# A change to a kernel

A Trainium2 kernel in raw Bass. Each change is traced through the code before it is run; then its result is given, and at the end why.

## The inputs

From the reference program:

~~~python
kernel_name = 'mk_prb_d1_jaxref_r4_6976b7'
~~~

The reference program's inputs, by name, type and shape:

~~~text
L0_attn_x: float32 [4, 2048, 256]
L0_attn_Wq: float32 [256, 1024]
L0_attn_Wk: float32 [256, 1024]
L0_attn_Wv: float32 [256, 512]
L0_attn_conv_q: float32 [1024, 4]
L0_attn_conv_k: float32 [1024, 4]
L0_attn_conv_v: float32 [512, 4]
L0_attn_Wb: float32 [256, 8]
L0_attn_Wa: float32 [256, 8]
L0_attn_A_log: float32 [8]
L0_attn_dt_bias: float32 [8]
L0_attn_Wg: float32 [256, 512]
L0_attn_norm_w: float32 [64]
L0_attn_Wo: float32 [512, 256]
L0_ffn_Wg: float32 [256, 8]
L0_ffn_W1: float32 [8, 256, 512]
L0_ffn_b1: float32 [8, 512]
L0_ffn_W2: float32 [8, 512, 256]
L0_ffn_b2: float32 [8, 256]
~~~

## The kernel

This version passes the check below. Parts that the changes do not touch are left out, as marked.

~~~python
from contextlib import ExitStack
import concourse.bass as bass
from concourse import mybir
ALU = mybir.AluOpType
ACT = mybir.ActivationFunctionType
F32 = mybir.dt.float32
BF16 = mybir.dt.bfloat16
I32 = mybir.dt.int32
AX_X = mybir.AxisListType.X
P = 128
GROUP = 4
GT = GROUP * P
D = 256
DC = D // P
# ... lines 15 to 17 left out
H = 8
DK = 128
DV = 64
TAPS = 4
QKV = 2 * H + H * DV // P
VC = H * DV // P
SMALL = E + 2 * H
NEG = -30000.0
# ... lines 26 to 28 left out
LANES = 4
CT = P // LANES
LT = GROUP * CT
NSTAT = 4 + LANES
WIDE = 128
def bc(ap, axis, n):
    ap = ap.unsqueeze(axis)
    shape = list(ap.shape)
    shape[axis] = n
    return ap.to_broadcast(shape)
def col(t, i):
    return t[:, bass.ds(i, 1)]
def build(nc, x, Wq, Wk, Wv, cq, ck, cv, Wb, Wa, A_log, dt_bias, Wg, norm_w, Wo, Wr, W1, b1, W2, b2, out):
    B, T, _ = x.shape
    N = B * T
    NT = N // P
    NG = N // GT
    MT = 2 * NT + E
    xf = x.rearrange("b t d -> (b t) d")
    of = out.rearrange("b t d -> (b t) d")
    xn_d = nc.dram_tensor("xn_rows", [N, D], F32, kind="Internal").ap()
# ... lines 50 to 52 left out
    yg_d = nc.dram_tensor("expert_out", [MT * P, D], F32, kind="Internal").ap()
    stat_d = nc.dram_tensor("token_stats", [P, NT, NSTAT, H], F32, kind="Internal").ap()
    dims = (B, T, N, NT, NG, MT)
    with ExitStack() as ctx:
        def sb(name, shape, dt=F32):
            return ctx.enter_context(nc.sbuf_tensor(name, shape, dt))
        keep = {
            "ident": sb("ident", [P, P]), "tri_q": sb("tri_q", [P, CT]), "tri_gt": sb("tri_gt", [P, P]),
# ... lines 61 to 66 left out
        attention_params = {
            "wqkv": sb("att_wqkv", [P, DC, QKV * P]), "wg": sb("att_wg", [P, DC, H * DV]), "wo": sb("att_wo", [P, VC, D]),
            "cw": sb("att_cw", [P, QKV, TAPS]), "nw": sb("att_nw", [P, 1]),
            "loaded": ctx.enter_context(nc.semaphore("att_params")),
        }
        attention_sources = (
            [(attention_params["wqkv"][:, :, a * P:b * P], w.rearrange("(c p) n -> p c n", p=P)) for a, b, w in
             ((0, H, Wk), (H, H + VC, Wv), (H + VC, QKV, Wq))]
            + [(attention_params["cw"][:, a:b, :], w.rearrange("(c p) k -> p c k", p=P)) for a, b, w in
               ((0, H, ck), (H, H + VC, cv), (H + VC, QKV, cq))]
            + [(attention_params["wg"][:, :, :], Wg.rearrange("(c p) n -> p c n", p=P)),
               (attention_params["wo"][:, :, :], Wo.rearrange("(c p) n -> p c n", p=P)),
               (attention_params["nw"][0:DV, :], norm_w.rearrange("(n a) -> n a", a=1)),
               (attention_params["nw"][DV:P, :], norm_w.rearrange("(n a) -> n a", a=1))])
        with ExitStack() as expert_ctx:
            def load(name, shape, source):
                return (expert_ctx.enter_context(nc.sbuf_tensor("moe_" + name, shape, F32)), source,
                        expert_ctx.enter_context(nc.semaphore("moe_loaded_" + name)))
            expert_params = (
                load("w1", [P, E, DC, HID], W1.rearrange("e (c p) n -> p e c n", p=P)),
                load("w2", [P, E, HC, D], W2.rearrange("e (c p) n -> p e c n", p=P)),
                load("b1r", [E * HC, P], b1.rearrange("e (c p) -> (e c) p", p=P)),
                load("b2b", [P, E, D], b2.rearrange("(o e) n -> o e n", o=1).to_broadcast([P, E, D])),
# ... lines 90 to 93 left out
def norm_and_route(nc, keep, dims, xf, Wr, Wb, Wa, A_log, dt_bias, xn_d, xnT_d, ids_d, stat_d, expert_params):
    B, T, N, NT, NG, MT = dims
    ident, tri_q, tri_gt, ones = keep["ident"], keep["tri_q"], keep["tri_gt"], keep["ones"]
    slot, wtop, tile_expert, tile_row = keep["slot"], keep["wtop"], keep["tile_expert"], keep["tile_row"]
    NI = NG // 2
    TI = 2 * GROUP
    CHOOSE, PLACE = 12, 6
    with ExitStack() as ctx:
        def sb(name, shape, dt=F32):
            return ctx.enter_context(nc.sbuf_tensor("route_" + name, shape, dt))
        def sem(name):
            return ctx.enter_context(nc.semaphore("route_" + name))
# ... lines 106 to 109 left out
        x_in = sb("x_in", [P, 2, GROUP, D])
        xn = sb("xn", [P, 2, GROUP, D])
# ... lines 112 to 145 left out
        x_v = xf.rearrange("(l g a t) d -> l g t a d", l=LANES, a=GROUP, t=CT)
        xn_v = xn_d.rearrange("(g a p) d -> g p a d", a=GROUP, p=P)
        NCONST = 15 + 2 * (LANES - 1) + LANES
        counts = {}
        @block.sync
        def _(sp):
            sp.dma_start(w_small[:, :, 0:E], Wr.rearrange("(c p) e -> p c e", p=P)).then_inc(params, 16)
            sp.dma_start(w_small[:, :, E:E + H], Wb.rearrange("(c p) e -> p c e", p=P)).then_inc(params, 16)
            sp.dma_start(w_small[:, :, E + H:SMALL], Wa.rearrange("(c p) e -> p c e", p=P)).then_inc(params, 16)
            sp.dma_start(alog[:, :], A_log.rearrange("(a h) -> a h", a=1).to_broadcast([P, H])).then_inc(params, 16)
            sp.dma_start(dtb[:, :], dt_bias.rearrange("(a h) -> a h", a=1).to_broadcast([P, H])).then_inc(params, 16)
            with sp.Fori(0, NG // 2) as i:
                for par in range(2):
                    g = 2 * i + par
                    sp.wait_ge(xn_made, 4 * g + 4)
                    for l in range(LANES):
                        sp.dma_start(x_in[CT * l:CT * l + CT, par], x_v[l, bass.ds(g, 1)].rearrange("o t a d -> (o t) a d")).then_inc(x_loaded[par], 16)
        @block.gpsimd
        def _(pool):
# ... lines 165 to 187 left out
            for l in range(LANES):
                r = slice(CT * l, CT * l + CT)
                if l + 1 < LANES:
                    pool.memset(tri_le[r, CT * l + CT:P], 0.0).then_inc(consts, 1)
                if l:
                    pool.memset(tri_gt[r, 0:CT * l], 0.0).then_inc(consts, 1)
                pool.tensor_copy(tri_q[r, :], tri_le[r, r]).then_inc(consts, 1)
# ... lines 195 to 222 left out
        def _(dve):
# ... lines 224 to 227 left out
            def normalise(i, par):
                g = 2 * i + par
                dve.wait_ge(x_loaded[par], 16 * LANES * i + 16 * LANES)
# ... lines 231 to 237 left out
                nc.vector.tensor_scalar(var_eps[:, par], mv[:, par, :, 1], LN_EPS, None, ALU.add).then_inc(ve_done, 1)
            def scale(i, par):
# ... lines 240 to 246 left out
                V.tensor_scalar(sharp[:, :], sharp[:, :], -0.5, 1.5, ALU.mult, ALU.add).then_inc(rstd_done, 1)
# ... lines 248 to 265 left out
            rw = bc(rank_w[:, :], 1, TI)
            def choose_two(i):
# ... lines 268 to 275 left out
                for hot, top, source in ((first_hot, top1, logit), (second_hot, top2, others[:, :, :])):
# ... lines 277 to 279 left out
                    link(V.tensor_tensor(marked[:, :, :], source, bc(best, 2, E), op=ALU.is_equal))
                    link(V.tensor_tensor(marked[:, :, :], marked[:, :, :], rw, op=ALU.mult))
                    link(V.tensor_reduce(pick[:, :], marked[:, :, :], op=ALU.max, axis=AX_X))
                    link(V.tensor_tensor(mine, marked[:, :, :], bc(pick[:, :], 2, E), op=ALU.is_equal))
                    if hot is first_hot:
                        link(V.scalar_tensor_tensor(out=others[:, :, :], in0=mine, scalar=-3.0e38, in1=logit, op0=ALU.mult, op1=ALU.add))
                link(V.tensor_tensor(picked[:, :, :], first_hot[:, bass.ds(TI * i, TI), :], second_hot[:, bass.ds(TI * i, TI), :], op=ALU.add))
                assert n[0] == CHOOSE
            def place_two(i):
# ... lines 289 to 294 left out
                link(V.tensor_tensor(place[:, :, :], psR[:, 0, 0:TI * E].rearrange("p (t e) -> p t e", e=E), bc(taken[:, :], 1, TI), op=ALU.add))
                link(V.tensor_tensor(taken[:, :], psR[:, 1, 0:E], taken[:, :], op=ALU.add))
# ... lines 297 to 300 left out
                for k, work in enumerate((marked, others)):
                    V.tensor_reduce(spot[:, these, k], work[:, :, :], op=ALU.add, axis=AX_X).then_inc(placed, 1)
# ... lines 303 to 337 left out
            link(V.tensor_scalar(beyond[:, :], taken[:, :], part[:, 0:1], None, ALU.add))
# ... lines 339 to 342 left out
            link(V.tensor_scalar(tot[:, :], tot[:, :], float(P - 1), None, ALU.add))
# ... lines 344 to 347 left out
            link(V.tensor_tensor_scan(out=end[:, :], data0=tiles_f[:, :], data1=zer8[:, :], initial=0.0, op0=ALU.add, op1=ALU.add))
            link(V.tensor_scalar(room[:, :], tiles_f[:, :], -float(P), float(N + P), ALU.mult, ALU.add))
            link(V.tensor_tensor(jcmp[0:1, :, :], bc(jt[0:1, :], 2, E), bc(end[0:1, :], 1, MT), op=ALU.is_ge))
            link(V.tensor_reduce(jsum[0:1, :], jcmp[0:1, :, :], op=ALU.add, axis=AX_X))
            link(V.tensor_scalar(jsum[0:1, :], jsum[0:1, :], float(E - 1), None, ALU.min))
            link(V.tensor_copy(tile_expert[0:1, :], jsum[0:1, :]))
            link(V.tensor_tensor(jrow[0:1, :, :], jcmp[0:1, :, :], bc(room[0:1, :], 1, MT), op=ALU.mult))
            link(V.tensor_reduce(jsum[0:1, :], jrow[0:1, :, 0:E - 1], op=ALU.add, axis=AX_X))
            link(V.scalar_tensor_tensor(out=jsum[0:1, :], in0=jt[0:1, :], scalar=float(P), in1=jsum[0:1, :], op0=ALU.mult, op1=ALU.add))
            link(V.tensor_scalar(jcmp[0:1, :, 0], jcmp[0:1, :, E - 1], -1.0, 1.0, ALU.mult, ALU.add))
# ... lines 358 to 361 left out
            for k, hot in enumerate((first_hot, second_hot)):
                link(V.tensor_tensor(big[k][:, :, :], hot[:, :, :], bc(base[:, :], 1, NT), op=ALU.mult))
                link(V.tensor_reduce(r1[k][:, :], big[k][:, :, :], op=ALU.add, axis=AX_X))
                link(V.tensor_tensor(r1[k][:, :], spot[:, :, k], r1[k][:, :], op=ALU.add))
                link(V.tensor_copy(slot[:, :, k], r1[k][:, :]))
            dve.wait_ge(a_step, 1)
            link(V.tensor_scalar(total[:, :], second[:, :], 1.0, None, ALU.add))
# ... lines 369 to 372 left out
            link(V.tensor_tensor(a_in[:, :, :], lg[:, :, E + H:SMALL], bc(dtb[:, :], 1, NT), op=ALU.add))
# ... lines 374 to 377 left out
            link(V.tensor_scalar(s[:, :, :], u[:, :, :], 2.0, None, ALU.add))
# ... lines 379 to 381 left out
            link(V.tensor_scalar(acc[:, :, :], s2[:, :, :], 1.0 / 17, 1.0 / 15, ALU.mult, ALU.add))
            for k in (13, 11, 9, 7, 5, 3, 1):
                link(V.tensor_tensor(acc[:, :, :], acc[:, :, :], s2[:, :, :], op=ALU.mult))
                link(V.tensor_scalar(acc[:, :, :], acc[:, :, :], 1.0 / k, None, ALU.add))
            link(V.tensor_tensor(acc[:, :, :], acc[:, :, :], s[:, :, :], op=ALU.mult))
            link(V.tensor_scalar(a_in[:, :, :], a_in[:, :, :], 0.0, None, ALU.max))
            link(V.scalar_tensor_tensor(out=acc[:, :, :], in0=acc[:, :, :], scalar=2.0, in1=a_in[:, :, :], op0=ALU.mult, op1=ALU.add))
            link(V.scalar_tensor_tensor(out=stat[:, :, 1, :], in0=acc[:, :, :], scalar=-1.0, in1=bc(expa[:, :], 1, NT), op0=ALU.mult, op1=ALU.mult))
            g_at = n[0]
            link(V.tensor_scalar(pos[:, :, :], pos[:, :, :], 1.0, None, ALU.add))
# ... lines 392 to 396 left out
        def _(act):
# ... lines 398 to 401 left out
            def store(i, par, more):
# ... lines 403 to 407 left out
                nc.scalar.activation(xnT[:, par, 0], psT[:, par, 0], ACT.Copy).then_inc(xnT_done, 1)
                if more:
# ... lines 410 to 426 left out
            for k in range(2 + LANES):
# ... lines 428 to 431 left out
            act.wait_ge(a_step, 6 + LANES)
            act.dma_start(stat_d, stat[:, :, :, :]).then_inc(stat_stored, 16)
            act.wait_ge(stat_stored, 16)
            for par in range(2):
                act.wait_ge(rows_stored[par], 8 * NG + 16)
            for par in range(2):
                act.wait_ge(cols_stored[par], 8 * NG + 16)
        @block.tensor
        def _(pe):
# ... lines 441 to 447 left out
            def columns_logits(i, par):
# ... lines 449 to 451 left out
                for c in range(DC):
                    for a in range(GROUP):
                        last = nc.tensor.transpose(psT[:, par, c, :].rearrange("p (l a t) -> p a l t", l=LANES, a=GROUP)[:, a],
# ... lines 455 to 458 left out
                for a in range(GROUP):
                    for c in range(DC):
                        for l in range(LANES):
                            last = nc.tensor.matmul(psL[CT * l:CT * l + CT, par, a * SMALL:(a + 1) * SMALL],
                                                    xnT[:, par, c, LT * l + CT * a:LT * l + CT * a + CT],
                                                    w_small[:, c, :], start=(c == 0), stop=(c == DC - 1), tile_position=(0, CT * l))
# ... lines 465 to 484 left out
            for l, dst in enumerate((psL[:, 0], psL[:, 1], psT[:, 0, 0], psT[:, 0, 1])):
                r = slice(CT * l, CT * l + CT)
                nc.tensor.matmul(dst[:, 0:NT * H], ones[r, :], stat[r, :, 1, :], start=True, stop=True, tile_position=(CT * l, 0)).then_inc(mm_step, 1)
def experts(nc, keep, dims, expert_params, xn_d, ids_d, yg_d, attention_sources, attention_loaded):
    B, T, N, NT, NG, MT = dims
    ident, tile_expert, tile_row = keep["ident"], keep["tile_expert"], keep["tile_row"]
    last_row = E * (N + P) - P
    with ExitStack() as ctx:
        def sb(name, shape, dt=F32):
            return ctx.enter_context(nc.sbuf_tensor("moe_" + name, shape, dt))
        def pair(name):
            return [ctx.enter_context(nc.psum_tensor(f"moe_{name}{i}", [P, 512], F32)) for i in range(2)]
        def sem(name):
            return ctx.enter_context(nc.semaphore("moe_" + name))
        (w1, _, w1_loaded), (w2, _, w2_loaded), (b1r, _, b1_loaded), (b2b, _, b2_loaded) = expert_params
        ids = sb("ids", [P, 2, 16], I32)
        xt = sb("xt", [P, 2, D]); xT = sb("xT", [P, 2, DC, P])
        b1T = sb("b1T", [P, E * HC])
        w1s = sb("w1s", [P, 2, DC, HID]); hT = sb("hT", [P, 2, HC, P]); y = sb("y", [P, 2, D])
# ... lines 504 to 531 left out
        def _(sp):
            def load_ids(q, par):
                sp.dma_start(ids[:, par], ids_d[tile_slots(sp, 2 * q + par), 0:16]).then_inc(ids_loaded[par], 16)
            for par in range(2):
                load_ids(0, par)
            for tile, source in attention_sources:
                sp.dma_start(tile, source).then_inc(attention_loaded, 16)
            with sp.Fori(1, MT // 2) as q:
                for par in range(2):
                    sp.wait_ge(x_loaded[par], 16 * q)
# ... lines 542 to 567 left out
        def _(act):
# ... lines 569 to 571 left out
            nc.scalar.activation(b1T[:, :], psY[1][:, 0:E * HC], ACT.Copy).then_inc(b1_kept, 1)
            act.wait_ge(b1_kept, 1)
            def step(cur, nxt, prev):
                if nxt:
# ... lines 576 to 579 left out
                    nc.scalar.activation(xT[:, par], psX[par][:, 0:D].rearrange("p (c n) -> p c n", c=DC), ACT.Copy).then_inc(xT_done, 1)
# ... lines 581 to 591 left out
        def _(dve):
# ... lines 593 to 596 left out
            def step(cur, nxt, prev):
# ... lines 598 to 603 left out
                if prev:
# ... lines 605 to 610 left out
                    nc.vector.tensor_tensor(y[:, par], psY[par][:, 0:D], b2b[:, bass.ds(e, 1), :].rearrange("p o n -> p (o n)"), op=ALU.add).then_inc(y_done, 1)
            steps(dve, step)
        @block.tensor
        def _(pe):
# ... lines 615 to 622 left out
            def step(cur, nxt, prev):
# ... lines 624 to 642 left out
                if prev:
# ... lines 644 to 648 left out
                    for c in range(HC):
                        last = nc.tensor.matmul(psY[par][:, 0:D], hT[:, par, c], w2[:, bass.ds(e, 1), c].rearrange("p o n -> p (o n)"),
# ... lines 651 to 654 left out
def attention(nc, keep, dims, loaded_params, NPARAM, xf, xnT_d, yg_d, stat_d, of):
    B, T, N, NT, NG, MT = dims
    ident, tri_q, tri_gt = keep["ident"], keep["tri_q"], keep["tri_gt"]
    U = GROUP * H
    HU = U // 2
    PAIRS = QKV // 2
    KP = H // 2
    VP = VC // 2
    INVERT = 9 + 2 * 30
    HV = H * DV
    DONE = 16 * LANES
    assert U == 32 and CT == 32 and B == LANES and T == NG * LT
    with ExitStack() as ctx:
# ... lines 668 to 679 stand in the diff
        nk = sb("nk", [P, U]); knorm = sb("knorm", [P, U])
        nq_rows = sb("nq_rows", [P, GROUP, CT]); nq = sb("nq", [P, GROUP, CT])
        qg = sb("qg", [P, 2, H, CT])
# ... lines 683 to 693 stand in the diff
        pS = ctx.enter_context(nc.psum_tensor("att_psS", [P, 2, 512], F32))
        pD, pE = pS[:, 0], pS[:, 1]
        norm_bank = pB[:, 1, 0:P]
        names = {
            "tensor": "proj_ready gate_ready norms_mm dexp_ready kk_ready qk_ready vtr_ready ktok_ready "
                      "ks_ready s_read w_ready aw_ready sup_ready otr_ready wo_ready",
            "scalar": "tap3_done tails_done silu_done sq_ready gate_done dec_done ktok_done w_spread t2_done oT_done",
            "vector": "tap taps_done norm_read nq_done nk_done kk_used qk_used vr_done elim "
                      "ks_scaled r_done o_sum s_half s_done ss_done o2_done o3_done acc1_done acc2_done fin_done",
# ... lines 703 to 711 left out
        masks = ctx.enter_context(nc.semaphore("att_masks"))
# ... lines 713 to 716 left out
        def wait(eng, name, count):
            if not isinstance(count, int) or count + CREDIT > 0:
                eng.wait_ge(s[name], count + CREDIT)
# ... lines 720 to 735 left out
        def by_lane(ap):
            return ap.rearrange("p (l t) -> p l t", l=LANES)
        def pair_by_lane(ap):
            return ap.rearrange("p h (l t) -> p h l t", l=LANES)
        def lane_rows(l):
            return slice(CT * l, CT * l + CT)
        def lane_cols(l, c):
            return slice(P * c + CT * l, P * c + CT * l + CT)
        def chunk_cols(c):
            return slice(P * c, P * c + P)
        def xt_cols(l, c):
            return slice(LT * l + CT * c, LT * l + CT * c + CT)
        def heads(ap):
            return ap.rearrange("p (h v) -> p h v", h=H)
        def token_bank(c):
            return pE if c % 2 else pD
        def gate_bank(c):
# ... lines 753 to 758 stand in the diff
            first()
            for m in range(NG - 1):
                scan(m, m % 2, m + 1)
            scan(NG - 1, 1, None)
        x_v = xf.rearrange("(l g a t) d -> l g t a d", l=LANES, a=GROUP, t=CT)
        out_v = of.rearrange("(l n t) d -> l n t d", l=LANES, t=CT)
        @block.sync
        def _(sp):
            def load_columns(m):
                wait(sp, "proj_ready", PAIRS * m)
                wait(sp, "gate_ready", GROUP * m)
                sp.dma_start(xt[:, :, :], xnT_d[:, :, bass.ds(m * GT, GT)]).then_inc(xt_loaded, 16)
            def load_stats(m, par):
                wait(sp, "ktok_done", 2 * GROUP * (m - 1))
                wait(sp, "t2_done", GROUP * (m - 1))
                wait(sp, "ks_scaled", GROUP * (m - 1))
                wait(sp, "sd_done", GROUP * (m - 1))
                sp.dma_start(mst[:, par], stat_d[:, bass.ds(m * GROUP, GROUP), :, :]).then_inc(mst_loaded, 16)
            def load_rows(m):
                wait(sp, "fin_done", GROUP * m)
                for q in out_stored:
                    sp.wait_ge(q, 2 * DONE * m + DONE)
# ... lines 781 to 787 stand in the diff
                load_columns(0)
                load_stats(0, 0)
            def scan(m, par, f):
                load_rows(m)
# ... lines 792 to 798 stand in the diff
                sp.wait_ge(q, 2 * DONE * NG + DONE)
        @block.tensor
        def _(pe):
            credits(pe, "tensor")
            pe.wait_ge(params, 16 * NPARAM)
            MM, TR = nc.tensor.matmul, nc.tensor.transpose
            def project(m, j):
# ... lines 806 to 810 left out
                elif j == KP:
# ... lines 812 to 815 left out
                    wait(pe, "oT_done", GROUP * m - 1)
                elif j == KP + 1:
                    wait(pe, "kk_used", 2 * m + 2)
                else:
                    wait(pe, "taps_done", PAIRS * m + j - 1)
                for h in range(2):
                    for c in range(DC):
                        last = MM(pair_bank(m, j)[:, h, :], wqkv[:, c, (2 * j + h) * P:(2 * j + h + 1) * P], xt[:, c, :], start=(c == 0), stop=(c == DC - 1))
                last.then_inc(s["proj_ready"], 1)
            def project_gate(m, c):
# ... lines 826 to 832 stand in the diff
                    wait(pe, "gate_done", GROUP * m + 3)
                for d in range(DC):
                    for l in range(LANES):
                        last = MM(gate_bank(c)[lane_rows(l), :], xt[:, d, xt_cols(l, c)], wg[:, d, :], start=(d == 0), stop=(d == DC - 1),
                                  tile_position=(0, CT * l))
                last.then_inc(s["gate_ready"], 1)
            def norms(m, i):
# ... lines 840 to 842 left out
                for h in (2 * i, 2 * i + 1):
                    for l in range(LANES):
                        last = MM(norm_bank[lane_rows(l), :], sel[:, CT - h:2 * CT - h], sq[:, h % 2, :].rearrange("p (c l t) -> p l c t", c=GROUP, l=LANES)[:, l],
                                  start=(h == 0), stop=(h == H - 1), tile_position=(0, CT * l))
                last.then_inc(s["norms_mm"], 1)
            def decays(m, cp):
                wait(pe, "qg_ready", 2 * m + cp + 1)
                if cp == 0:
                    wait(pe, "norm_read", m)
# ... lines 852 to 858 stand in the diff
                    for l in range(LANES):
                        kc = kT[:, par, i % H, lane_cols(l, 2 * cp + i // H)]
                        last = MM(pA[lane_rows(l), cp, CT * i:CT * i + CT], kc, kc, start=True, stop=True, tile_position=(0, CT * l))
                last.then_inc(s["kk_ready"], 1)
            def queries(m, par, cp):
                wait(pe, "silu_done", PAIRS * (m + 1))
                wait(pe, "vr_done", GROUP * (m + 1))
                for i in range(HU):
                    for l in range(LANES):
                        cols = lane_cols(l, 2 * cp + i // H)
                        last = MM(pS[lane_rows(l), cp, CT * i:CT * i + CT], kT[:, par, i % H, cols], qT[:, i % H, cols],
                                  start=True, stop=True, tile_position=(0, CT * l))
                last.then_inc(s["qk_ready"], 1)
            def values(m, c):
# ... lines 873 to 878 left out
                for j in range(VC):
                    last = TR(token_bank(c)[:, j * P:(j + 1) * P], vc[:, j, chunk_cols(c)], ident[:, :])
                last.then_inc(s["vtr_ready"], 1)
            def tokens(m, par, c, g):
                n = GROUP * m + c
                wait(pe, "ktok_done", 2 * n + g)
                for h in range(4):
                    last = TR(pB[:, 0, h * P:(h + 1) * P], kT[:, par, 4 * g + h, chunk_cols(c)], ident[:, :])
                last.then_inc(s["ktok_ready"], 1)
            def read_keys(m, par, c):
# ... lines 889 to 891 left out
                wait(pe, "s_done", n)
                wait(pe, "o_sum", n)
                for h in range(H):
                    for l in range(LANES):
                        last = MM(pC[lane_rows(l), 0, DV * h:DV * h + DV], kT[:, par, h, lane_cols(l, c)], S[:, l, DV * h:DV * h + DV],
                                  start=True, stop=True, tile_position=(0, CT * l))
                last.then_inc(s["ks_ready"], 1)
            def read_queries(m, c):
                n = GROUP * m + c
                wait(pe, "oT_done", n - 1)
                if c == 0:
                    wait(pe, "gate_done", GROUP * (m + 1))
                for h in range(H):
                    for l in range(LANES):
                        last = MM(pC[lane_rows(l), 1, DV * h:DV * h + DV], qT[:, h, lane_cols(l, c)], S[:, l, DV * h:DV * h + DV],
                                  start=True, stop=True, tile_position=(0, CT * l))
                last.then_inc(s["s_read"], 1)
            def solve(m, c):
# ... lines 910 to 913 left out
                for h in range(H):
                    for l in range(LANES):
                        r = lane_rows(l)
                        last = MM(pC[r, 0, DV * h:DV * h + DV], Y[r, c * H + h, :], R[r, DV * h:DV * h + DV],
                                  start=True, stop=True, tile_position=(CT * l, CT * l))
                last.then_inc(s["w_ready"], 1)
            def apply_state(m, c, two):
                n = GROUP * m + c
# ... lines 922 to 928 stand in the diff
                    wait(pe, "s_half", n + 1)
                for h in range(H):
                    last = MM(pS[:, h // 4, 2 * DV * (h % 4):2 * DV * (h % 4) + 2 * DV], ktok[:, c % 2, h, :], W[:, h, 2 * two:2 * two + 2, :],
                              start=True, stop=True)
                last.then_inc(s["sup_ready"], 1)
            def apply_scores(m, par, c):
                n = GROUP * m + c
                wait(pe, "w_spread", 2 * n + 2)
                apart(pe)
                for h in range(H):
                    for l in range(LANES):
                        r = lane_rows(l)
                        last = MM(pC[r, 0, DV * h:DV * h + DV], AT[r, par, c * H + h, :], W[r, h, l, :],
                                  start=True, stop=True, tile_position=(CT * l, CT * l))
                last.then_inc(s["aw_ready"], 1)
            def turn(m, c):
                n = GROUP * m + c
                wait(pe, "o3_done", n + 1)
                if c + 1 < GROUP:
                    wait(pe, "t2_done", n + 2)
                else:
                    wait(pe, "s_done", n + 1)
                for j in range(VC):
                    last = TR(turned(c)[:, j * P:(j + 1) * P], O3[:, j * P:(j + 1) * P], ident[:, :])
                last.then_inc(s["otr_ready"], 1)
# ... lines 954 to 963 stand in the diff
                keys(f, par, 1)
                if m is not None:
                    out(m, 2)
                    turn(m, 3)
                project(f, 5)
                if m is not None:
                    out(m, 3)
# ... lines 971 to 975 left out
                project(f, 7)
                tokens(f, par, 1, 0)
                values(f, 0)
                values(f, 1)
                project(f, 8)
                tokens(f, par, 1, 1)
                norms(f, 0)
# ... lines 983 to 988 stand in the diff
                norms(f, 2)
                queries(f, par, 0)
                queries(f, par, 1)
                project_gate(f, 3)
            def first():
                project(0, 0)
                project(0, 1)
                pe.wait_ge(consts, NCONST)
                pe.wait_ge(masks, 2)
                decays(0, 0)
                project(0, 2)
                decays(0, 1)
                project(0, 3)
                project(0, 4)
                after_keys(0, 0, None)
            def scan(m, par, f):
                more = f is not None
# ... lines 1006 to 1013 stand in the diff
                        if more:
                            project(f, 0)
                    solve(m, c)
                    if c:
                        read_queries(m, c)
                    if c in (1, 2):
                        tokens(m, par, c + 1, 0)
                    apply_state(m, c, 0)
                    apply_scores(m, par, c)
                    if more and c == 0:
# ... lines 1024 to 1029 left out
                    if more and c == 3:
                        decays(f, 1)
                    if more:
                        project(f, c + 1)
                if more:
# ... lines 1035 to 1041 left out
        def _(act):
# ... lines 1043 to 1046 left out
            A = nc.scalar.activation
            def tap3(m, par, j):
# ... lines 1049 to 1052 left out
                A(tails[:, 2 * j:2 * j + 2, :, :], pair_by_lane(pair_bank(m, j)[:, :, :])[:, :, :, LT - 3:LT], ACT.Copy).then_inc(s["tails_done"], 1)
                for h in range(2):
                    last = A(dst[:, h, :], pair_bank(m, j)[:, h, :], ACT.Copy, scale=cw[:, 2 * j + h, TAPS - 1:TAPS])
                last.then_inc(s["tap3_done"], 1)
            def silu(m, par, j):
# ... lines 1058 to 1065 left out
                for h in range(2):
                    last = A(conv_dst(j, par)[:, h, :].rearrange("p (c l t) -> p l c t", c=GROUP, l=LANES),
                             conv(j)[:, h, :].rearrange("p (l c t) -> p l c t", l=LANES, c=GROUP), ACT.Silu)
                last.then_inc(s["silu_done"], 1)
            def squares(m, par, j):
                wait(act, "silu_done", PAIRS * m + j + 1)
                wait(act, "norms_mm", GROUP * m + j - Q0)
                A(sq[:, :, :], conv_dst(j, par), ACT.Square).then_inc(s["sq_ready"], 1)
            def silu_gate(m, c):
                wait(act, "gate_ready", GROUP * m + c + 1)
                wait(act, "o3_done", GROUP * m)
                A(gate[:, c, :], gate_bank(c), ACT.Silu).then_inc(s["gate_done"], 1)
            def decays(m, par, cp):
                wait(act, "dexp_ready", 2 * m + cp + 1)
                wait(act, "aw_ready", GROUP * (m - 1))
                A(AT[:, par, units(cp), :], pB[:, 1, :].rearrange("p (u n) -> p u n", u=HU), ACT.Exp).then_inc(s["dec_done"], 1)
            def tokens(m, par, c, g):
# ... lines 1083 to 1087 left out
                for h in range(4 * g, 4 * g + 4):
                    last = A(ktok[:, c % 2, h, :], pB[:, 0, (h % 4) * P:(h % 4 + 1) * P], ACT.Copy, scale=mst[:, par, c, 3, h:h + 1])
                last.then_inc(s["ktok_done"], 1)
            def read(m, par, c):
# ... lines 1092 to 1094 left out
                for h in range(H):
                    last = A(t2[:, DV * h:DV * h + DV], pC[:, 1, DV * h:DV * h + DV], ACT.Copy, scale=mst[:, par, c, 2, h:h + 1])
                last.then_inc(s["t2_done"], 1)
            def spread(m, c):
                n = GROUP * m + c
                wait(act, "w_ready", n + 1)
                for two in range(2):
                    wait(act, "sup_ready", 2 * n - 1 + two)
                    if two == 0:
                        wait(act, "aw_ready", n)
                    for l in (2 * two, 2 * two + 1):
                        r = lane_rows(l)
                        last = A(W[r, :, l, :], heads(pC[r, 0, :]), ACT.Copy)
                    last.then_inc(s["w_spread"], 1)
# ... lines 1109 to 1116 stand in the diff
                    turn(m, 3)
                tap3(f, par, 5)
                silu_gate(f, 0)
                tokens(f, par, 0, 0)
                silu(f, par, 4)
                tap3(f, par, 6)
                tokens(f, par, 0, 1)
# ... lines 1124 to 1152 left out
            def scan(m, par, f):
                more = f is not None
                other = 1 - par
                for c in range(GROUP):
                    if c == 0:
                        read(m, par, 0)
                    if more:
# ... lines 1160 to 1163 left out
                    if more and c == 0:
# ... lines 1165 to 1171 left out
                    if more:
                        silu(f, other, c)
                    if more and c == 3:
                        decays(f, other, 1)
                if more:
                    after_keys(f, other, m)
                else:
                    turn(m, 3)
            sweep(act, scan, first)
        @block.vector
        def _(dve):
            credits(dve, "vector")
# ... lines 1184 to 1190 stand in the diff
                wait(dve, "tap3_done", PAIRS * m + j + 1)
                dst, src = conv(j), pair_bank(m, j)
                for d in range(1, TAPS):
                    for h in range(2):
                        if d > 1:
                            wait(dve, "tap", i + 2 * (d - 2) + h + 1)
                        late = by_lane(dst[:, h, :])[:, :, d:LT]
                        V.scalar_tensor_tensor(out=late, in0=by_lane(src[:, h, :])[:, :, 0:LT - d], scalar=cw[:, 2 * j + h, TAPS - 1 - d:TAPS - d],
                                               in1=late, op0=ALU.mult, op1=ALU.add).then_inc(s["tap"], 1)
                        yield
# ... lines 1201 to 1203 left out
                V.tensor_tensor(head, head, corr[:, 2 * j:2 * j + 2, :, :], op=ALU.add).then_inc(s["taps_done"], 1)
                yield
# ... lines 1206 to 1208 left out
            def query_norms(m):
                wait(dve, "norms_mm", GROUP * (m + 1))
                V.tensor_scalar(nq_rows[:, :, :], norm_bank.rearrange("p (c t) -> p c t", c=GROUP), L2_EPS, RMS_EPS * DK * DV,
                                ALU.add, ALU.mult).then_inc(s["norm_read"], 1)
# ... lines 1213 to 1215 left out
            def queries(m, par, cp):
# ... lines 1217 to 1219 left out
                V.tensor_tensor(at, pS[:, cp, :].rearrange("p (u n) -> p u n", u=HU), at, op=ALU.mult).then_inc(s["qk_used"], 1)
            def values(m, c):
# ... lines 1222 to 1225 left out
                V.tensor_tensor(heads(vr[:, c, :]), heads(token_bank(c)), bc(knorm[:, c * H:(c + 1) * H], 2, DV), op=ALU.mult).then_inc(s["vr_done"], 1)
            def keys(m, par, cp):
# ... lines 1228 to 1230 left out
                V.tensor_tensor(Y[:, units(cp), :], pA[:, cp, :].rearrange("p (u n) -> p u n", u=HU), AT[:, par, units(cp), :],
                                op=ALU.mult).then_inc(s["kk_used"], 1)
            def invert(m, par, others):
# ... lines 1234 to 1247 left out
                link(V.tensor_scalar(nk_lane[:, :], diagonal, L2_EPS, None, ALU.add), True)
# ... lines 1249 to 1252 left out
                link(V.scalar_tensor_tensor(out=lanes[:, :, :], in0=lanes[:, :, :], scalar=-1.0, in1=bc(eps_lane[:, :], 1, CT),
                                            op0=ALU.mult, op1=ALU.mult))
                link(V.memset(diagonal, 1.0))
                for j in range(1, 31):
# ... lines 1257 to 1259 left out
                    link(V.tensor_tensor(lanes[:, j + 1:32, 0:j], lanes[:, j + 1:32, 0:j], tmp, op=ALU.add))
                link(V.tensor_tensor(lanes[:, :, :], lanes[:, :, :], bc(eps_lane[:, :], 2, CT), op=ALU.mult))
# ... lines 1262 to 1265 left out
            def read(m, par, c):
# ... lines 1267 to 1270 left out
                V.tensor_tensor(heads(ks), heads(pC[:, 0, :]), bc(mst[:, par, c, 2, :], 2, DV), op=ALU.mult).then_inc(s["ks_scaled"], 1)
            def residual(m, c):
# ... lines 1273 to 1276 left out
                V.tensor_tensor(R[:, :], vr[:, c, :], ks, op=ALU.subtract).then_inc(s["r_done"], 1)
            def apply_state(m, c, two):
# ... lines 1279 to 1283 left out
                V.tensor_tensor(new, pS[:, :, :].rearrange("p b (h l v) -> p (b h) l v", l=2, v=DV), old,
                                op=ALU.add).then_inc(s["s_done" if two else "s_half"], 1)
            def apply_scores(m, c):
# ... lines 1287 to 1290 left out
                V.tensor_tensor(O[:, :], pC[:, 0, :], t2[:, :], op=ALU.add).then_inc(s["o_sum"], 1)
            def expert_rows(m, c):
# ... lines 1293 to 1297 left out
                V.scalar_tensor_tensor(out=xr[:, c, :], in0=yb[:, c, 0, :], scalar=wt[:, c, 0:1], in1=xr[:, c, :], op0=ALU.mult, op1=ALU.add).then_inc(s["acc1_done"], 1)
            def expert_rows_2(m, c):
                n = GROUP * m + c
                wait(dve, "acc1_done", n + 1)
                V.scalar_tensor_tensor(out=xr[:, c, :], in0=yb[:, c, 1, :], scalar=wt[:, c, 1:2], in1=xr[:, c, :], op0=ALU.mult, op1=ALU.add).then_inc(s["acc2_done"], 1)
            def squares_sum(m, c):
# ... lines 1304 to 1306 left out
                V.tensor_reduce(ss[:, :], heads(osq), op=ALU.add, axis=AX_X).then_inc(s["ss_done"], 1)
            def scale_out(m, c):
                n = GROUP * m + c
                wait(dve, "f_done", n + 1)
                V.tensor_tensor(heads(O[:, :]), heads(O[:, :]), bc(fo[:, :], 2, DV), op=ALU.mult).then_inc(s["o2_done"], 1)
                wait(dve, "o2_done", n + 1)
                wait(dve, "gate_done", n + 1)
                wait(dve, "otr_ready", n)
                V.tensor_tensor(O3[:, :], O[:, :], gate[:, c, :], op=ALU.mult).then_inc(s["o3_done"], 1)
# ... lines 1316 to 1323 stand in the diff
                    scale_out(m, 3)
                for _ in range(2):
                    next(values_first)
                keys(f, par, 0)
                keys(f, par, 1)
                def others():
                    if m is not None:
                        out(m, 2)
                        yield
                    yield from values_first
                    if m is not None:
                        out(m, 3)
                        yield
                    for j in range(5, 8):
                        yield from taps(f, par, j)
                    for c in (0, 1):
                        values(f, c)
                        yield
                    yield from taps(f, par, 8)
                    for c in (2, 3):
# ... lines 1344 to 1349 stand in the diff
                    yield
                invert(f, par, others())
            def first():
                for j in range(KP):
                    all_taps(0, 0, j)
                after_keys(0, 0, None)
            def scan(m, par, f):
                more = f is not None
                for c in range(GROUP):
# ... lines 1359 to 1366 stand in the diff
                        queries(m, par, 1)
                        query_norms(m)
                    for _ in range(2):
                        next(fill, None)
                    if c:
                        scale_out(m, c - 1)
                    for _ in range(2):
# ... lines 1374 to 1382 left out
                if more:
# ... lines 1384 to 1390 left out
        def _(pool):
            credits(pool, "gpsimd")
            G = pool
            G.memset(corr[:, 0:H, :, :], 0.0).then_inc(s["k_halo"], 1)
            G.memset(corr[:, H:QKV, :, :], 0.0).then_inc(s["vq_halo"], 1)
            for step in ("k_halo_step", "vq_halo_step"):
                G.sem_inc(s[step], 4)
            G.memset(identb[:, :], 0.0).then_inc(consts, 1)
# ... lines 1399 to 1407 left out
            G.affine_select(out=identb[:, :], in_=identb[:, :], compare_op=ALU.not_equal, fill=1.0, base=0,
# ... lines 1409 to 1411 left out
            def tap_weight(d, w):
                return bc(cw[:, :, d:d + 1], 2, LANES).to_broadcast([P, QKV, LANES, w])
            def halo(m, name, a, b, done):
# ... lines 1415 to 1417 left out
                G.tensor_tensor(corr[:, a:b, :, 0:3], tails[:, a:b, :, 0:3], tap_weight(0, 3)[:, a:b], op=ALU.mult).then_inc(step, 1)
                for d in (1, 2):
                    w = 3 - d
                    G.tensor_tensor(ctmp[:, a:b, :, 0:w], tails[:, a:b, :, d:3], tap_weight(d, w)[:, a:b], op=ALU.mult).then_inc(step, 1)
                    wait(G, now, 4 * m + 2 * d)
                    last = G.tensor_tensor(corr[:, a:b, :, 0:w], corr[:, a:b, :, 0:w], ctmp[:, a:b, :, 0:w], op=ALU.add)
# ... lines 1424 to 1429 left out
            def value_query_halo(m):
                halo(m, "vq_halo", H, QKV, PAIRS * m)
            def gather(m):
# ... lines 1433 to 1438 left out
                for c in range(GROUP):
                    for k in range(2):
                        G.indirect_dma_start(yb[:, c, k, :], None, yg_d[:, :], bass.IndirectOffsetOnAxis(ap=sidx[:, c, k:k + 1], axis=0)).then_inc(y_loaded, 16)
            def decay_sums(m, par, cp):
                G.wait_ge(mst_loaded, 16 * m + 16)
                wait(G, "dexp_ready", 2 * m + cp)
                G.tensor_tensor(qg[:, :, :, :], bc(bc(tri_q[:, :], 1, H), 1, 2), bc(mst[:, par, 2 * cp:2 * cp + 2, 1, :], 3, CT),
# ... lines 1446 to 1450 left out
            def read(m, par, c, two):
                n = GROUP * m + c
                wait(G, "s_done" if two else "s_half", n)
                G.wait_ge(mst_loaded, 16 * m + 16)
                new, old = (t[:, 2 * two:2 * two + 2, :].rearrange("p l (h v) -> p l h v", h=H) for t in (Sd, S))
                G.tensor_tensor(new, old, bc(mst[:, par, c, 4 + 2 * two:6 + 2 * two, :], 3, DV),
                                op=ALU.mult).then_inc(s["sd_done" if two else "sd_half"], 1)
            def squares(m, c):
# ... lines 1459 to 1461 left out
                G.tensor_tensor(osq, O[:, :], O[:, :], op=ALU.mult).then_inc(s["osq_done"], 1)
            def factor(m, c):
# ... lines 1464 to 1466 left out
                G.tensor_tensor(f1[:, :], ss[:, :], nq[:, c, 0:H], op=ALU.add).then_inc(s["f_step"], 1)
# ... lines 1468 to 1470 left out
            def after_keys(f, par, more):
                if more:
# ... lines 1473 to 1481 left out
            def scan(m, par, f, last):
                more = f is not None
                for c in range(GROUP):
                    if more and c == 0:
# ... lines 1486 to 1488 left out
                    elif more:
# ... lines 1490 to 1493 left out
                    elif more:
                        read(f, 1 - par, 0, 1)
                    factor(m, c)
                    if more and c == 0:
                        value_query_halo(f)
                    if more and c == 1:
                        decay_sums(f, 1 - par, 1)
                if more:
                    after_keys(f, 1 - par, not last)
            sweep(pool, lambda m, par, f: scan(m, par, f, isinstance(f, int) and f == NG - 1), first)
# ... lines 1504 to 1521 left out
~~~

## The check

Each version is built for the chip and then run in the instruction-level simulator with its race detector on. The run must end, and the outputs must be finite and agree with the reference within bounds. A version can fail by a data race, a semaphore race, a deadlock, NaN or inf, wrong values, a read of memory that it has not written, or a refusal by the build. The simulator fills memory that was never written with NaN and refuses most reads of bytes that still belong to an earlier tile. The race detector takes semaphore waits and drains, with what follows from them, as order. Queue order serves between TensorE's matmuls and transposes, except in the row-tile case below; on another engine it does not order a compute instruction's write after an earlier compute instruction's read, whatever the distance. It also counts as data races, when nothing orders them, two engines on one PSUM bank and 32-partition quadrant, reads included; two matmuls from different row tiles of one tiling mode into one bank and quadrant; and two Pool instructions in which different Q7 cores both read or both write the same 16 partitions, the cores being counted from each operand's start partition. A wait on an engine's compute instruction covers its earlier compute instructions. Most reads of SBUF or PSUM bytes last written under another tensor's name are refused, padding included.

## Change 1, to the kernel above

~~~diff
--- before.py
+++ after.py
@@ -668,12 +668,12 @@
         def sb(name, shape, dt=F32):
             return ctx.enter_context(nc.sbuf_tensor("att_" + name, shape, dt))
         wqkv, wg, wo, cw, nw, params = (loaded_params[n] for n in ("wqkv", "wg", "wo", "cw", "nw", "loaded"))
-        identb = sb("identb", [P, P], BF16); negb = sb("negb", [P, HU, CT], BF16)
+        identb = sb("identb", [P, P], BF16); negb = sb("negb", [P, CT], BF16)
         half = sb("half", [P, U]); mhalf = sb("mhalf", [P, H])
         sel = sb("sel", [P, 64])
         xt = sb("xt", [P, DC, GT])
         kT = sb("kT", [P, 2, H, GT]); qT = sb("qT", [P, H, GT]); vc = sb("vc", [P, VC, GT]); cv = sb("cv", [P, 2, 2, GT]); sq = sb("sq", [P, 2, GT])
-        tails = sb("tails", [P, QKV, LANES, 3]); corr = sb("corr", [P, QKV, LANES, 3]); ctmp = sb("ctmp", [P, QKV, LANES, 3])
+        tails = sb("tails", [P, QKV, LANES, 3]); corr = sb("corr", [P, QKV, LANES, 3]); ctmp = sb("ctmp", [P, QKV, LANES, 2])
         gate = sb("gate", [P, GROUP, HV])
         mst = sb("mst", [P, 2, GROUP, NSTAT, H]); wt = sb("wt", [P, GROUP, 2]); sidx = sb("sidx", [P, GROUP, 2], I32)
         nk_lane = sb("nk_lane", [P, CT]); rn_lane = sb("rn_lane", [P, CT]); beta_lane = sb("beta_lane", [P, CT]); eps_lane = sb("eps_lane", [P, CT])
@@ -683,11 +683,11 @@
         Y = sb("Y", [P, U, CT]); AT = sb("AT", [P, 2, U, CT])
         lanes = sb("lanes", [P, CT, CT]); lane_t = sb("lane_t", [P, 256]); vr = sb("vr", [P, GROUP, HV]); ktok = sb("ktok", [P, 2, H, P])
         S = sb("S", [P, LANES, HV]); Sd = sb("Sd", [P, LANES, HV])
-        passing = sb("passing", [P, 2, HV]); ks, osq = passing[:, 0], passing[:, 1]
+        ks = sb("ks", [P, HV])[:, :]; osq = ks
         R = sb("R", [P, HV]); W = sb("W", [P, H, LANES, DV])
         t2 = sb("t2", [P, HV]); O = sb("O", [P, HV]); O3 = sb("O3", [P, HV])
         ss = sb("ss", [P, H]); f1 = sb("f1", [P, H]); fo = sb("fo", [P, H])
-        oT = sb("oT", [P, VC, P]); yb = sb("yb", [P, GROUP, 2, D]); xr = sb("xr", [P, GROUP, D])
+        oT = sb("oT", [P, 3, VC, P]); yb = sb("yb", [P, GROUP, 2, D]); xr = sb("xr", [P, GROUP, D])
         pA = ctx.enter_context(nc.psum_tensor("att_psA", [P, 2, 512], F32))
         pB = ctx.enter_context(nc.psum_tensor("att_psB", [P, 2, 512], F32))
         pC = ctx.enter_context(nc.psum_tensor("att_psC", [P, 2, 512], F32))
@@ -753,6 +753,10 @@
             return token_bank(c) if c < 2 else pC[:, 1, :]
         def turned(c):
             return pC[:, 1, :] if c + 1 < GROUP else pD
+        def out_bank(c):
+            return pE[:, 0:D] if c >= 2 else pB[:, 0, D * c:D * c + D]
+        def outs_made(m, c):
+            return GROUP * m + (c if m == NG - 1 else (c + 2) % GROUP) + 1
         def units(cp):
             return slice(HU * cp, HU * cp + HU)
         def sweep(eng, scan, first):
@@ -781,7 +785,7 @@
                 for l in range(LANES):
                     sp.dma_start(xr[lane_rows(l), :, :], x_v[l, bass.ds(m, 1)].rearrange("o t a d -> (o t) a d")).then_inc(xr_loaded, 16)
             def store(m, c):
-                wait(sp, "fin_done", GROUP * m + c + 1)
+                wait(sp, "fin_done", outs_made(m, c))
                 for l in range(LANES):
                     sp.dma_start(out_v[l, bass.ds(GROUP * m + c, 1)].rearrange("o t d -> (o t) d"), xr[lane_rows(l), c, :]).then_inc(out_stored[c % 2], 16)
             def first():
@@ -792,7 +796,7 @@
                 if f is not None:
                     load_columns(f)
                     load_stats(f, 1 - par)
-                for c in range(GROUP):
+                for c in range(GROUP) if f is None else (2, 3, 0, 1):
                     store(m, c)
             sweep(sp, scan, first)
             for q in out_stored:
@@ -826,7 +830,7 @@
                 if c == 0:
                     wait(pe, "oT_done", GROUP * m)
                 elif c == 1:
-                    wait(pe, "fin_done", GROUP * m)
+                    wait(pe, "fin_done", GROUP * m - 2)
                 elif c == 2:
                     wait(pe, "taps_done", PAIRS * (m + 1) - 1)
                 else:
@@ -852,7 +856,7 @@
                 else:
                     wait(pe, "dec_done", 2 * m + 1)
                 MM(pB[:, 1, :], tri_gt[:, :], qg[:, :, :, :], start=True, stop=False)
-                MM(pB[:, 1, :], identb[:, :], negb[:, :, :], start=False, stop=True).then_inc(s["dexp_ready"], 1)
+                MM(pB[:, 1, :], identb[:, :], bc(negb[:, :], 1, HU), start=False, stop=True).then_inc(s["dexp_ready"], 1)
             def keys(m, par, cp):
                 wait(pe, "silu_done", PAIRS * m + KP)
                 for i in range(HU):
@@ -922,7 +926,8 @@
                 wait(pe, "w_spread", 2 * n + two + 1)
                 if two == 0:
                     wait(pe, "ktok_done", 2 * n + 2)
-                    wait(pe, "fin_done", n - 1 if c else n)
+                    if c == 0:
+                        wait(pe, "fin_done", n)
                     wait(pe, "s_done", n)
                     wait(pe, "qk_used", 2 * (m + 1))
                 else:
@@ -954,10 +959,13 @@
             def out(m, c):
                 n = GROUP * m + c
                 wait(pe, "oT_done", n + 1)
-                wait(pe, "s_done", n + (2 if c + 1 < GROUP else 1))
-                wait(pe, "fin_done", n)
+                if c >= 2:
+                    wait(pe, "s_done", GROUP * (m + 1))
+                    wait(pe, "fin_done", outs_made(m, c) - 1)
+                else:
+                    wait(pe, "ktok_done", 2 * GROUP * (m + 1) + (4 if m < NG - 1 else 0))
                 for j in range(VC):
-                    last = MM(pE[:, 0:D], oT[:, j, :], wo[:, j, :], start=(j == 0), stop=(j == VC - 1))
+                    last = MM(out_bank(c), oT[:, min(c, 2), j, :], wo[:, j, :], start=(j == 0), stop=(j == VC - 1))
                 last.then_inc(s["wo_ready"], 1)
             def after_keys(f, par, m):
                 keys(f, par, 0)
@@ -983,6 +991,9 @@
                 values(f, 2)
                 values(f, 3)
                 project(f, 9)
+                if m is not None:
+                    out(m, 0)
+                    out(m, 1)
                 norms(f, 1)
                 read_keys(f, par, 0)
                 project_gate(f, 2)
@@ -1006,8 +1017,9 @@
                 for c in range(GROUP):
                     if c:
                         read_keys(m, par, c)
-                    if c >= 2:
-                        out(m, c - 2)
+                    if not more and c == 3:
+                        out(m, 0)
+                        out(m, 1)
                     if c == 0:
                         read_queries(m, 0)
                         norms(m, 3)
@@ -1109,8 +1121,11 @@
             def turn(m, c):
                 n = GROUP * m + c
                 wait(act, "otr_ready", n + 1)
-                wait(act, "wo_ready", n)
-                A(oT[:, :, :], turned(c).rearrange("p (j n) -> p j n", j=VC), ACT.Copy).then_inc(s["oT_done"], 1)
+                if c == 3:
+                    wait(act, "wo_ready", outs_made(m, 2))
+                else:
+                    wait(act, "wo_ready", outs_made(m - 1, 3 if c == 2 else c))
+                A(oT[:, min(c, 2), :, :], turned(c).rearrange("p (j n) -> p j n", j=VC), ACT.Copy).then_inc(s["oT_done"], 1)
             def after_keys(f, par, m):
                 tap3(f, par, 4)
                 if m is not None:
@@ -1184,7 +1199,7 @@
             dve.wait_ge(params, 16 * NPARAM)
             dve.wait_ge(consts, NCONST)
             V = nc.vector
-            V.tensor_scalar(negb[:, :, :], bc(tri_q[:, :], 1, HU), -1.0, -NEG, ALU.add, ALU.mult).then_inc(masks, 1)
+            V.tensor_scalar(negb[:, :], tri_q[:, :], -1.0, -NEG, ALU.add, ALU.mult).then_inc(masks, 1)
             V.tensor_scalar(wo[:, :, :], wo[:, :, :], nw[:, 0:1], DV ** 0.5, ALU.mult, ALU.mult).then_inc(masks, 1)
             def taps(m, par, j):
                 i = TAP_OPS * (PAIRS * m + j)
@@ -1316,8 +1331,8 @@
             def out(m, c):
                 n = GROUP * m + c
                 wait(dve, "acc2_done", n + 1)
-                wait(dve, "wo_ready", n + 1)
-                V.tensor_tensor(xr[:, c, :], pE[:, 0:D], xr[:, c, :], op=ALU.add).then_inc(s["fin_done"], 1)
+                wait(dve, "wo_ready", outs_made(m, c))
+                V.tensor_tensor(xr[:, c, :], out_bank(c), xr[:, c, :], op=ALU.add).then_inc(s["fin_done"], 1)
             def after_keys(f, par, m):
                 values_first = taps(f, par, 4)
                 if m is not None:
@@ -1344,6 +1359,11 @@
                         values(f, c)
                         yield
                     yield from taps(f, par, 9)
+                    if m is not None:
+                        out(m, 0)
+                        yield
+                        out(m, 1)
+                        yield
                     read(f, par, 0)
                     yield
                     residual(f, 0)
@@ -1359,8 +1379,9 @@
                     if c:
                         read(m, par, c)
                         residual(m, c)
-                    if c >= 2:
-                        out(m, c - 2)
+                    if not more and c == 3:
+                        out(m, 0)
+                        out(m, 1)
                     fill = taps(f, 1 - par, c) if more else iter(())
                     if c == 0:
                         queries(m, par, 0)
~~~

### Trace

1. Hunks in order.
   - `negb` shrinks to [P, CT].
   - `ctmp` shrinks to last dimension 2.
   - `ks` and `osq` become one [P, HV] tile.
   - `oT` grows to three slots.
   - `out_bank(c)` is new: `pE[:, 0:D]` for c >= 2, `pB[:, 0, D*c:D*c+D]` for c < 2. `outs_made` is new.
   - sync `store` takes its `fin_done` count from `outs_made` and stores in the order 2, 3, 0, 1 in non-last groups.
   - `project_gate` c=1 waits for `fin_done` 4m-2.
   - The decay matmul broadcasts `negb`.
   - PE `apply_state` keeps its `fin_done` wait only at c=0.
   - PE `out` has new waits, bank and `oT` slot. `out(m,0)` and `out(m,1)` move into `after_keys`, or to c=3 of the last scan.
   - ACT `turn` has new `wo_ready` waits and an `oT` slot.
   - DVE builds the smaller `negb`. DVE `out` has a new bank and count, and its calls move in the same way as PE's.

2. `negb` operand. HU = U/2 = 16 and CT = 32. `bc(negb[:, :], 1, HU)` is [P, 16, 32] with step 0 on the middle dimension, so 512 columns, the width of `pB[:, 1, :]`. The content was already `tri_q` repeated over the middle dimension, so the values match. The one writer is the first DVE op, counted on `masks`, and `first()` has `pe.wait_ge(masks, 2)` before `decays(0, 0)`. The moving operand stays bf16 in SBUF. Legal and ordered.

3. `ctmp`. The visible uses are for d in (1, 2) with w = 3-d, so 2 and 1. Slices `0:w` fit in 2. The d=0 product goes directly to `corr`. Lines 1424 to 1429 are not printed.

4. Space. `oT` goes from 4*128*4 = 2048 B to 6144 B: +4096. `negb` goes from 1024 to 64: -960. `ctmp` loses 20*4*4 = 320. The `passing` tile goes from 4096 to 2048: -2048. Net growth is 768 B.
   The printed attention tiles sum as follows:
   - parameters 28996; `identb` through `sel` 736; `xt` 4096; `kT` 32768; `qT` 16384; `vc` 8192; `cv` 8192; `sq` 4096
   - `tails`/`corr`/`ctmp` 2560; `gate` 8192; `mst` 2048; small tiles 64+512+256+1024; `qg` 2048; `Y` 4096; `AT` 8192
   - `lanes` and `lane_t` 5120; `vr` 8192; `ktok` 8192; `S`/`Sd` 16384; `ks` 2048; `R` 2048; `W` 8192
   - `t2`/`O`/`O3` 6144; `ss`/`f1`/`fo` 96; `oT` 6144; `yb` 8192; `xr` 4096

   Total about 207300 B. With `ident`, `tri_q`, `tri_gt` and, if it is [P, P], `ones`, it is about 208964 B against roughly 208 KiB = 212992 B. `slot`, `wtop` and the tile lists depend on NT, and lines 61 to 66 are not printed. About 4 KB remains for them, so no overflow is shown.

5. The `ks`/`osq` alias. Does Pool's `squares` overwrite `ks` while `residual` reads it? If `squares(m,c)` waits for `o_sum` n+1, as its reading of `O` requires, the chain runs r_done, w_ready, aw_ready, o_sum, so `residual` is over. Does DVE `read(m, c+1)` overwrite `osq` while `squares_sum(m,c)` still reads it? PE `read_keys(m, c+1)` waits for `s_done` and `o_sum` of n, and DVE waits on its result. Whether `squares_sum` precedes the second `apply_state` on DVE lies in lines 1374 to 1382, and the waits of `read` lie in 1267 to 1270. Undecided from the print; no fault is counted.

6. `outs_made`. Take NG = 4. For m=0: c=2 gives 1, c=3 gives 2, c=0 gives 3, c=1 gives 4. PE `after_keys` issues out(0,2), out(0,3), out(0,0), out(0,1), and DVE the same, so the counts fit. For m=3, the last: 13, 14, 15, 16 in order 0, 1, 2, 3. The arguments are Python ints because `sweep` unrolls with `range`. `outs_made(-1, ...)` is at most 0, harmless in `wait`. The sync order 2, 3, 0, 1 agrees with the counts, and the alternation `out_stored[c % 2]` keeps two stores per semaphore per group.

7. `oT` slots. Slot 0 for turn(m,0) needs out(m-1,0) finished: `outs_made(m-1, 0)` = 4(m-1)+3. Slot 1 likewise waits for 4m. Slot 2 at c=2 needs out(m-1,3), which is 4(m-1)+2, and at c=3 it needs out(m,2), `outs_made(m, 2)`. Each wait covers the last reader of its slot.

8. `pE`. `project_gate(f,1)` uses `pE` and waits for `fin_done` 4f-2, exactly out(f-1,2) and out(f-1,3), the two outputs in `pE`. `apply_state(f,0,0)` waits for `fin_done` 4f, so the group's four outputs are read out before state products overwrite `pS`. Later c in a non-last group has no `pE` output in between. In the last scan out(m,0) and out(m,1) also go to `pB`. The dropped `fin_done` waits are replaced by bank choice.

9. `pB[:, 0]` against the key transposes. out(m,0) for m < NG-1 waits for `ktok_done` 8(m+1)+4: tokens(f,0,0), (f,0,1), (f,1,0), (f,1,1) all read by ACT. The next printed writer, tokens(f,par,2,0) at c=1, follows apply_state(f,0,0) in the PE queue with its `fin_done` 4f. So tokens and outputs are separated.

10. Do out(m,0) and out(m,1) keep apart from each other? `out_bank(0)` = `pB[:, 0, 0:256]` and `out_bank(1)` = `pB[:, 0, 256:512]`. At 4 bytes, bytes 0 to 1023 and 1024 to 2047 share the single 2 KiB bank, on all 128 partitions. The PE queue holds `out(m, 0)` then `out(m, 1)` directly. The waits of out(m,1) are `oT_done` n+1 = 4m+2 and `ktok_done`, the same count as for out(m,0). Neither involves DVE's output add, and the old `wait(pe, "fin_done", n)` is gone from this branch.

11. The DVE side for m=0, NG > 1: out(0,0) waits for `acc2_done` 1 and `wo_ready` `outs_made(0,0)` = 3. PE's out(0,0) delivers that 3. DVE then reads `pB[:, 0, 0:256]` in `V.tensor_tensor(xr..., out_bank(c), xr...)`. PE at that time issues four matmuls into `pB[:, 0, 256:512]`. Could another wait put DVE after PE's out(0,1)? That needs `wo_ready` 4 or a later PE increment, and DVE awaits neither before its own out(0,0). The preceding `taps(f, 9)` depends on project(f,9), earlier in the PE queue. Could PE be after DVE? `fin_done` 3 is not awaited. Neither order exists.

12. The last group repeats it: DVE waits for `wo_ready` 4m+1 while PE's out(m,1) waits only for `oT_done` 4m+2 and `ktok_done` 8(m+1). The Trainium skill's PSUM page says disjoint columns do not help: a TensorE write and a VectorE read on one bank and quadrant collide, and guarding must be by bank. The columns themselves are disjoint, so values would stay right in a plain run, and no wait cycle appears.

13. Weighing. Counts, `oT` slots, the `pE` handovers and the mask operand hold. The `ks`/`osq` alias and exact space rest on unprinted lines. The fault that stands is the unordered pair of PE out(m,1) writing and DVE out(m,0) reading PSUM bank `pB[:, 0]`, present for every group and first met in the sweep from m=0. The forecast is a data race report of the bank-conflict kind.

Verdict before the run: it fails with a data race (chance of passing: 8 in 100).

### Result

The version failed with a data race.

~~~text
PsumBankConflict: PSUM bank conflict (core 0): DVE READ(att_psB) and the earlier PE WRITE(att_psB) both use PSUM bank 2, partitions 0-31, and nothing orders them: the earlier instruction is PE instruction #3927 and engine DVE is only synchronized with PE instructions through #3923.
Prior Instruction I-4511 :  PE Matmult out=[dt.float32@att_psB_set+256:[[1024, 128], [1, 256]]] in=[dt.float32@att_wo_set+768:[[1024, 128], [1, 256]], dt.float32@att_oT_set+896:[[1536, 128], [1, 128]]] start_tensor_calc=False stop_tensor_calc=True tile_size=(128, 128) tile_position=(0, 0)  update:S[att_wo_ready]++1
Current Instruction I-26253 : DVE TensorTensor wait:S[att_wo_ready]>=7 out=[dt.float32@att_xr_set:[[1024, 128], [1, 256]]] in=[dt.float32@att_psB_set:[[1024, 128], [1, 256]], dt.float32@att_xr_set:[[1024, 128], [1, 256]]] op=AluOpType.add  update:S[att_fin_done]++1
~~~

## Trying a fix

Steps 10 and 11 found it. The wait `wo_ready`>=7 is `outs_made(0, 0)` with `CREDIT` added, so the read is out(0,0), synchronized through PE #3923. PE #3927, writing `att_psB` from column 256, is out(0,1)'s last matmul. DVE must await both outputs sharing the bank.

~~~diff
--- before.py
+++ after.py
@@ -1332,5 +1332,5 @@
                 n = GROUP * m + c
                 wait(dve, "acc2_done", n + 1)
-                wait(dve, "wo_ready", outs_made(m, c))
+                wait(dve, "wo_ready", outs_made(m, max(c, 1)))
                 V.tensor_tensor(xr[:, c, :], out_bank(c), xr[:, c, :], op=ALU.add).then_inc(s["fin_done"], 1)
             def after_keys(f, par, m):
~~~

DVE's first read of the bank now waits for 4m+4, or 4m+2 in the last group, hence for out(m,1)'s write. That write awaits only `oT_done` and `ktok_done`, so no printed wait closes a cycle. The `pE` pair keeps its `fin_done` handover, and no space changes. What remains open is the last group's path, which the failing run had not reached, and the `ks`/`osq` alias on left-out waits. Passing is likely. Chance of passing: 83 in 100.

The patched version passed the check.

The patch cures the fault: both halves are written before DVE reads either. The overlap that it rules out, of DVE's first add with PE's second output, is the bank conflict itself. "DVE must await both outputs" is too strong: PE's `out(m, 1)` could instead await `out(m, 0)`'s `fin_done`. Naming the group takes `CREDIT`, which is left out and added by `wait`, to be 4. The patched version was not run on a chip.

## Why change 1 failed

The rule is the check's, and the Trainium skill's PSUM page gives it too: two engines on one PSUM bank and 32-partition quadrant need an order, even at disjoint columns. Before the change all outputs went through `pE`, and PE's `wait(pe, "fin_done", n)` put each one after DVE's earlier adds.

A chip is exposed too: the page measures TensorE writes against VectorE reads in one bank and quadrant as `PSUM_COLLISION`, with mostly wrong read data, when the streams overlap.

The trace in hindsight. The forecast was right. Step 11 decided it, with step 10 giving the shared bank and the missing `fin_done` wait; step 12 carried it to the last group. Step 12's "values would stay right in a plain run" can be meant only of the simulator: on a chip a colliding read mostly returns wrong data, disjoint columns or not.

The message confirms step 11's choice of m=0: `outs_made(0, 0)` is 3, and `wait` adds `CREDIT`, which is 4 on a line not printed, giving 7.

Step 5 on the `ks`/`osq` alias, step 3 on `ctmp` and step 4 on space rested partly on left-out lines. The patched version keeps all three and passed, so they hold under the check.

To carry over. When accesses of two engines move into one PSUM bank, or a wait between them is dropped, check by bank and 32-partition quadrant, not by columns, that every such pair is ordered one way or the other, reads included.
